# A change to a kernel

A Trainium2 kernel in raw Bass. Each change is traced through the code before it is run; then its result is given, and at the end why.

## The inputs

From the reference program:

~~~python
kernel_name = 'mk_adaln_d1_jaxref_r8_c17eb3'
~~~

The reference program's inputs, by name, type and shape:

~~~text
L0_attn_x: float32 [2, 512, 256]
L0_attn_Wq: float32 [256, 256]
L0_attn_Wk: float32 [256, 256]
L0_attn_Wv: float32 [256, 256]
L0_attn_Wo: float32 [256, 256]
L0_attn_conv_w: float32 [256, 1, 4]
L0_attn_conv_b: float32 [256]
L0_attn_Wig: float32 [256, 256]
L0_attn_big: float32 [256]
L0_attn_Wog: float32 [256, 256]
L0_attn_bog: float32 [256]
L0_attn_Wg: float32 [256, 16]
L0_attn_bg: float32 [16]
L0_attn_vnw: float32 [16]
L0_attn_vnb: float32 [16]
L0_attn_mnw: float32 [16]
L0_attn_mnb: float32 [16]
L0_attn_gnw: float32 [256]
L0_attn_gnb: float32 [256]
L0_attn_ln1w: float32 [256]
L0_attn_ln1b: float32 [256]
L0_attn_ln2w: float32 [256]
L0_attn_ln2b: float32 [256]
L0_attn_Wgate: float32 [256, 1024]
L0_attn_Wval: float32 [256, 1024]
L0_attn_Wout: float32 [1024, 256]
L0_ffn_gate_weight: float32 [16, 256]
L0_ffn_gate_up_weights: float32 [16, 352, 256]
L0_ffn_down_weights: float32 [16, 256, 176]
L0_ffn_shared_gate_up: float32 [704, 256]
L0_ffn_shared_down: float32 [256, 352]
L0_c: float32 [2, 256]
L0_wmod: float32 [256, 1536]
~~~

## The kernel

This version passes the check below. Parts that the changes do not touch are left out, as marked.

~~~python
import concourse.bass as bass
from concourse import mybir
from contextlib import ExitStack
FP32 = mybir.dt.float32
FP32R = mybir.dt.float32r
ALU = mybir.AluOpType
ACT = mybir.ActivationFunctionType
AX = mybir.AxisListType
P = 128
NB = 2
T = 512
C = 256
KC = C // P
NT = T // P
NH, HD = 16, 16
KCONV = 4
PAD = KCONV - 1
FF = 1024
NF = FF // P
NE, FE = 16, 176
NG = NE + 1
HIDDEN = NE * FE + 2 * FE
NM = -(-HIDDEN // P)
WM = 2 * KC * P + C
TOPK = 4
EPS = 1e-5
LN_HALF = -0.6931471805599453
COLS = ["ln1w", "ln1b", "cw0", "cw1", "cw2", "cw3", "cb", "big", "bg", "bog", "gnw", "gnb", "ln2w", "ln2b"]
ONCE = ["vnw", "vnb", "mnw", "mnb"]
NPAR = 2 * len(COLS) + len(ONCE)
MATS = ["q", "k", "ig", "v", "ga", "og", "o"]
LOG_SET, SILU_SET = "natural_log_exp_and_others", "silu_and_others"
LEAD = 8
NQ = NM + LEAD
SLOTS = 4
NCH_FF, NCH_OUT = 4, 2
NR = NE * FE // P
ALL = 2
GATES = 3
ORDER = [NR, NR + 1, *range(6), NR + 2, *range(6, NR)]
def tile_of(q):
    return ORDER[q % NM]
def step_of(b, i):
    return i + LEAD * b
def gated_tile(b, i):
    return tile_of(step_of(b, i)) < NR
def gate_number(b, i):
    return sum(gated_tile(b, j) for j in range(i))
def gate_pieces(t):
    edges = sorted({t * P, (t + 1) * P, *(e * FE for e in range(NE + 1) if t * P < e * FE < (t + 1) * P)})
    return [(a // FE, a - t * P, b - t * P) for a, b in zip(edges, edges[1:])]
TENSOR_PLAN = """
# ... lines 53 to 59 stand in the diff
"""
POOL_PLAN = """
    vcentre wsm.0 wsm.1 wsm.2 wsm.3 wsm.4 wsm.5 wsm.6 chunkhi.0 chunk.0 sqq.0 chunkhi.1 chunk.1 rstd.0.2 rstd.1.0 rstd.1.1 sqq.1 sqk.1 sqv.1 chunkhi.2 chunk.2 rstd.1.2 chunkhi.3 chunk.3 chunkhi.4 chunk.4 chunkhi.5 chunk.5 rstd.0.3 rstd.1.3 elow.0 elow.1 elow.2 elow.3 elow.4 elow.5 elow.6 elow.7
"""
def plan(text):
    for step in text.split():
        name, *args = step.split(".")
        yield name, [int(a) for a in args]
def adaln_block_kernel(nc, x, cT, wmod, par, wsm, wff, wout, wgate, wmoe, sel, mats, out):
    ctx = ExitStack()
    with ctx:
        def sb(name, shape, dt=FP32):
            return ctx.enter_context(nc.sbuf_tensor(name, shape, dt))
        def sem(name):
            return ctx.enter_context(nc.semaphore(name))
        mats_sb = sb("mats_sb", [P, 3, P])
        ident, blk, cen = (mats_sb[:, i, :] for i in range(3))
        par_sb = sb("par_sb", [P, NPAR])
        half = sb("half", [P, NPAR])
        wg_sb = sb("wg_sb", [P, KC, NE])
        cT_sb = sb("cT_sb", [P, KC * NB])
        cs = sb("cs", [P, KC * NB])
        cB = sb("cB", [P, KC * NB, P])
        const = sb("const", [P, 6])
        mod = sb("mod", [P, NB, 3, C])
        modc = sb("modc", [P, 2 * KC, NB])
        gbc = sb("gbc", [P, KC, NB])
        gbtmp = sb("gbtmp", [P, KC, NB])
        gtmp = sb("gtmp", [P, 2, C])
        wsm_hi = sb("wsm_hi", [P, KC, len(MATS) * C], FP32R)
        wsm_lo = sb("wsm_lo", [P, KC, len(MATS) * C], FP32R)
        wff_hi = sb("wff_hi", [P, KC, 2 * FF], FP32R)
        wff_lo = sb("wff_lo", [P, KC, 2 * FF], FP32R)
        wout_hi = sb("wout_hi", [P, NF, C], FP32R)
        wout_lo = sb("wout_lo", [P, NF, C], FP32R)
        stage = sb("stage", [P, 2, 1024])
        wT = sb("wT", [NE, NB, T])
        w_rows = nc.dram_tensor("w_rows", (NB, NE, T), FP32)
# ... lines 98 to 100 left out
        W = [[sb(f"w{b}_{i}", [P, KC, T]) for i in range(7)] for b in range(NB)]
        a_hi = [sb(f"a_hi{b}", [P, KC, T], FP32R) for b in range(NB)]
        a_lo = [sb(f"a_lo{b}", [P, KC, T], FP32R) for b in range(NB)]
        b_hi = [sb(f"b_hi{b}", [P, KC, T], FP32R) for b in range(NB)]
        b_lo = [sb(f"b_lo{b}", [P, KC, T], FP32R) for b in range(NB)]
        st = [sb(f"st{b}", [P, NT, 6]) for b in range(NB)]
        mv = [sb(f"mv{b}", [P, NT, 2]) for b in range(NB)]
        rr = [sb(f"rr{b}", [P, NT]) for b in range(NB)]
        top8 = [sb(f"top8{b}", [P, NT, 8]) for b in range(NB)]
        sc = [sb(f"sc{b}", [P, NT, NE + 4]) for b in range(NB)]
        rep = [sb(f"rep{b}", [P, NT, NE + 4]) for b in range(NB)]
        sums = [sb(f"sums{b}", [P, NT]) for b in range(NB)]
        wres = [sb(f"wres{b}", [P, NT, NE]) for b in range(NB)]
        gate_b = [sb(f"gate_b{b}", [P, GATES, T]) for b in range(NB)]
        PS = [ctx.enter_context(nc.psum_tensor(f"ps{i}", [P, 2, T], FP32)) for i in range(4)]
        PA = lambda b: PS[2 * b]
        PB = lambda b: PS[2 * b + 1]
        H1, CV = PS[2], PS[3]
        tok = lambda ps: ps[:, :, :].rearrange("p a (t c) -> p (a t) c", c=C)
        k_home = [PA(0), W[1][2]]
        v_home = [PB(0), W[1][3]]
        wmod_raw = [W[0][2 + i] for i in range(3)]
        wsm_raw = [W[1][3 + i] for i in range(4)]
        v_raw = wsm_raw[MATS.index("v") // 2][:, :, MATS.index("v") % 2 * C:(MATS.index("v") % 2 + 1) * C]
        def col(name, c=0, of=None):
            j = 2 * COLS.index(name) + c if name in COLS else 2 * len(COLS) + ONCE.index(name)
            return (par_sb if of is None else of)[:, j:j + 1]
        def mat(w, name, k, m):
            o = MATS.index(name) * C + m * P
            return w[:, k, o:o + P]
        f32 = lambda ap: ap.bitcast(FP32)
        def tiles(p):
            return range(NT) if p == ALL else range(2 * p, 2 * p + 2)
        def parts(b, p):
            return 2 * b + p + 1 if p < ALL else 2 * b + 1
        S = {}
        def s(name):
            return S[name]
        for name in (
            "cT_in par_in x_again out_done "
            "cs_ready cB_ready const_ready par_half "
# ... lines 142 to 148 stand in the diff
            "gated out_hi out_lo wo_psum wo_sb tw_psum tw_used var2 rstd2 hn2_ready t2_psum h2_full h2_hi h2_lo "
            "g_psum v2_psum silu_done prod_done hid_hi hid_lo down_done acc_sb tm_psum tm_used "
            "var3 rstd3 hn3_ready t3_psum h3_full h3_lo lg_psum lg_sub exp_done wres_ready wt_psum wt_ready "
            "dve_order act_order pool_order moe_hi moe_ready msum_psum msum_sb msum_dve mt_psum y_ready"
        ).split():
            S[name] = sem(name)
        x_in = [sem(f"x_in{i}") for i in range(NB + 1)]
        wmod_in = [sem(f"wmod_in{i}") for i in range(3)]
        for name in "sqk_ready sqv_ready".split():
            for b in range(NB):
                S[f"{name}{b}"] = sem(f"{name}{b}")
        for name in "mg_psum mu_psum msilu mprod mgated mhi mlo mdown".split():
            for b in range(NB):
                S[f"{name}{b}"] = sem(f"{name}{b}")
        stage_in = [sem(f"stage_in{i}") for i in range(2)]
        wsm_in = [sem(f"wsm_in{i}") for i in range(4)]
        raw_in = [sem(f"raw_in{i}") for i in range(2)]
        w_rows_in = [sem(f"w_rows_in{b}") for b in range(NB)]
        gate_in = [[sem(f"gate_in{b}_{g}") for g in range(GATES)] for b in range(NB)]
        CH = [("ff", i) for i in range(NCH_FF)] + [("out", i) for i in range(NCH_OUT)]
        def chunk(c):
            kind, i = CH[c]
            slot = stage[:, c % 2, :]
            if kind == "ff":
                return (slot.rearrange("p (k n) -> p k n", k=KC), wff_hi[:, :, i * 512:(i + 1) * 512],
                        wff_lo[:, :, i * 512:(i + 1) * 512])
            return (slot.rearrange("p (f n) -> p f n", n=C), wout_hi[:, 4 * i:4 * i + 4, :],
                    wout_lo[:, 4 * i:4 * i + 4, :])
        def raw_slot(j):
            return W[1][4 + j][:, :, :].rearrange("p a n -> p (a n)")[:, 0:WM]
        flat = {id(w): w[:, :, :].rearrange("p k n -> p (k n)") for w in (wsm_hi, wsm_lo)}
        def mw(w, j, o=0, n=WM):
            return flat[id(w)][:, j * WM + o:j * WM + o + n]
        def mgu(w, j, k, which):
            return mw(w, j, (2 * k + which) * P, P)
        def mdn(w, j, m):
            return mw(w, j, 2 * KC * P + m * P, P)
        block = ctx.enter_context(nc.Block())
        @block.sync
        def _(sp):
            def load_wsm(i):
                n = min(2 * C, len(MATS) * C - i * 2 * C)
                sp.dma_start(wsm_raw[i][:, :, 0:n], wsm[:, :, i * 2 * C:i * 2 * C + n]).then_inc(wsm_in[i], 16)
# ... lines 192 to 212 left out
            for n, (kind, i) in enumerate(CH):
# ... lines 214 to 216 left out
                sp.dma_start(chunk(n)[0], src).then_inc(stage_in[n % 2], 16)
            for b in range(NB):
                sp.wait_ge(s("gated"), KC * (b + 1))
# ... lines 220 to 251 left out
        def _(pool):
            n = [0]
            def link(ins):
                ins.then_inc(s("pool_order"), 1)
                n[0] += 1
                pool.wait_ge(s("pool_order"), n[0])
# ... lines 258 to 279 left out
            def square(b, dst, src, given, ready, count, raw):
# ... lines 281 to 285 left out
                for c in range(KC):
                    pool.wait_ge(s(given), count + c + 1)
                    nc.gpsimd.tensor_tensor(W[b][dst][:, c, :], W[b][src][:, c, :], W[b][src][:, c, :],
                                            ALU.mult).then_inc(s(ready), 1)
            on_pool = [args[0] for name, args in plan(POOL_PLAN) if name == "chunkhi"]
            def chunk_high(c):
                pool.wait_ge(stage_in[c % 2], 16 * (c // 2 + 1))
                raw, hi, _ = chunk(c)
                nc.gpsimd.tensor_copy(hi, raw).then_inc(s("chunk_hi_pool"), 1)
            def chunk_low(c):
                raw, hi, lo = chunk(c)
# ... lines 297 to 301 left out
            def rstd(b, i):
                pool.wait_ge(s(f"var{i}"), parts(b, ALL) if i < 2 else b + 1)
                link(nc.gpsimd.tensor_scalar(rr[b][:, :], mv[b][:, :, 1], EPS, None, ALU.add))
                nc.gpsimd.tensor_tensor(rr[b][:, :], rr[b][:, :], const[:, 5:6].broadcast_to([P, NT]),
                                        ALU.pow).then_inc(s("rstd_b1" if i < 2 else f"rstd{i}"), 1)
# ... lines 307 to 309 left out
            steps = {
                "sqq": lambda b: square(b, 4, 1, "q_used", "sqq_ready", KC * b, 4),
                "sqk": lambda b: square(b, 5, 2, "k_used", f"sqk_ready{b}", 0, 6),
                "sqv": lambda b: square(b, 6, 3, "v_used", f"sqv_ready{b}", 0, 7),
                "wsm": wsm_low, "vcentre": centre_v, "chunkhi": chunk_high, "chunk": chunk_low, "rstd": rstd, "elow": moe_low,
# ... lines 315 to 320 left out
        def _(act):
            n = [0]
            loaded = [None]
            def link(ins):
                ins.then_inc(s("act_order"), 1)
                n[0] += 1
                act.wait_ge(s("act_order"), n[0])
# ... lines 328 to 330 left out
                    loaded[0] = name
            eps, tiny, epstiny, lnhalf, one = (const[:, i:i + 1] for i in range(5))
            def rsqrt(out, in_, bias, scale=1.0, bias2=0.0):
                table(LOG_SET)
                link(nc.scalar.activation(out, in_, ACT.Ln, bias=bias, scale=scale))
                return nc.scalar.activation(out, out, ACT.Exp, scale=-0.5, bias=bias2)
            table(SILU_SET)
            act.wait_ge(s("cT_in"), 16)
            nc.scalar.activation(cs[:, :], cT_sb[:, :], ACT.Silu).then_inc(s("cs_ready"), 1)
            act.wait_ge(s("const_ready"), 1)
            table(LOG_SET)
            def to_high_and_full(b, hi, full, ps, scale, bias, ready):
                for c in range(KC):
                    nc.scalar.activation(full(c), ps[:, c, :], ACT.Identity, scale=scale(c), bias=bias(c))
                    nc.scalar.activation(hi[:, c, :], ps[:, c, :], ACT.Identity, scale=scale(c),
                                         bias=bias(c)).then_inc(s(ready), 1)
            def wsm_high(m):
                if MATS[m] == "v":
                    act.wait_ge(s("vcentred"), 1)
                else:
                    act.wait_ge(wsm_in[m // 2], 32 if m // 2 == 3 else 16)
                nc.scalar.activation(wsm_hi[:, :, m * C:(m + 1) * C],
                                     wsm_raw[m // 2][:, :, (m % 2) * C:(m % 2 + 1) * C],
                                     ACT.Copy).then_inc(s("wsm_hi_ready"), 1)
            def shift(b):
                act.wait_ge(s("mod_shift"), b + 1)
                nc.scalar.activation(mod[:, b, 1, :], PB(0)[:, 0, C:2 * C], ACT.Identity, bias=one)
                nc.scalar.activation(mod[:, b, 0, :], PB(0)[:, 0, 0:C], ACT.Copy).then_inc(s("mod_shift_sb"), 1)
            def rstd(b, i, p):
                t = tiles(p)
                act.wait_ge(s(f"var{i}"), parts(b, p))
                rsqrt(rr[b][:, t[0]:t[-1] + 1], mv[b][:, t[0]:t[-1] + 1, 1], eps).then_inc(s(f"rstd{i}"), 1)
            def h1hi(b, c):
                act.wait_ge(s("par_in"), 32)
                act.wait_ge(s("t1_psum"), 3 if b else 2)
                nc.scalar.activation(a_hi[b][:, c, :], H1[:, c, :], ACT.Identity, scale=col("ln1w", c),
                                     bias=col("ln1b", c)).then_inc(s("h1_hi"), 1)
            def h1(b, c):
# ... lines 369 to 374 stand in the diff
            def q(b):
                for m in range(KC):
                    act.wait_ge(s("q_psum"), KC * b + m + 1)
                    nc.scalar.activation(W[b][1][:, m, :], (PB(0) if b == 0 else CV)[:, m, :],
                                         ACT.Copy).then_inc(s("q_used"), 1)
            def k(b):
                for m in range(KC):
                    act.wait_ge(s("k_psum"), KC * b + m + 1)
                    nc.scalar.activation(k_home[b][:, m, :], CV[:, m, :], ACT.Copy).then_inc(s("k_used"), 1)
            def v(b):
                act.wait_ge(s("wsm_ready"), 2)
                for m in range(KC):
                    act.wait_ge(s("v_psum"), KC * b + m + 1)
                    nc.scalar.activation(v_home[b][:, m, :], CV[:, m, :], ACT.Copy).then_inc(s("v_used"), 1)
            def sqk(b):
                if b:
                    act.wait_ge(s("wsm_ready"), 6)
                for c in range(KC):
                    act.wait_ge(s("k_psum"), KC * b + c + 1)
                    nc.scalar.activation(W[b][5][:, c, :], k_home[b][:, c, :], ACT.Square).then_inc(s(f"sqk_ready{b}"), 1)
            def sqv(b):
                if b:
                    act.wait_ge(s("wsm_ready"), 7)
                for c in range(KC):
                    act.wait_ge(s("v_psum"), KC * b + c + 1)
                    nc.scalar.activation(W[b][6][:, c, :], v_home[b][:, c, :], ACT.Square).then_inc(s(f"sqv_ready{b}"), 1)
            def xconv(b):
                table(SILU_SET)
                if b:
                    act.wait_ge(s("v_used"), KC)
                else:
                    act.wait_ge(s("mod_gate_sb"), NB)
                    act.wait_ge(s("modc_ready"), 1)
                for c in range(KC):
                    act.wait_ge(s("conv_ready"), KC * b + c + 1)
                    link(nc.scalar.activation(CV[:, c, :], W[b][0][:, c, :], ACT.Silu))
                    nc.scalar.activation(b_hi[b][:, c, :], CV[:, c, :], ACT.Copy).then_inc(s("x_hi"), 1)
            def tanh_half(b, dst, ps, bias, given, ready):
                table(SILU_SET)
                for c in range(KC):
                    act.wait_ge(s(given), KC * b + c + 1)
                    nc.scalar.activation(dst[:, c, :], ps[:, c, :], ACT.Tanh, scale=0.5,
                                         bias=col(bias, c, of=half)).then_inc(s(ready), 1)
            def ig(b):
                act.wait_ge(s("par_half"), 1)
                tanh_half(b, W[b][0], H1, "big", "ig_psum", "ig_tanh")
            def ga(b):
                act.wait_ge(s("par_half"), 1)
                tanh_half(b, gm[b], CV, "bg", "ga_psum", "ga_tanh")
            def og(b):
                act.wait_ge(s("a1_done"), KC * (b + 1))
                tanh_half(b, W[b][0], CV, "bog", "og_psum", "og_tanh")
            def rk(b):
                table(LOG_SET)
                for c in range(KC):
                    act.wait_ge(s("ssk_psum"), KC * b + c + 1)
                    rsqrt(W[b][5][:, c, :], H1[:, c, :], tiny, scale=float(HD),
                          bias2=lnhalf).then_inc(s("rk_ready"), 1)
            def rv(b):
                table(LOG_SET)
                for c in range(KC):
                    act.wait_ge(s("ssv_psum"), KC * b + c + 1)
                    rsqrt(W[b][6][:, c, :], H1[:, c, :], eps).then_inc(s("rv_ready"), 1)
            def sqm(b):
# ... lines 439 to 441 left out
            def rm(b):
# ... lines 443 to 446 left out
            def sqo(b):
# ... lines 448 to 450 left out
            def ro(b):
# ... lines 452 to 455 left out
            def gated(b):
                for c in range(KC):
                    act.wait_ge(s("gated"), KC * b + c + 1)
                    nc.scalar.activation(a_hi[b][:, c, :], PA(b)[:, c, :], ACT.Copy).then_inc(s("out_hi"), 1)
            def wo(b):
# ... lines 461 to 463 left out
            def h2hi(b, c):
                act.wait_ge(s("t2_psum"), b + 1)
                nc.scalar.activation(b_hi[b][:, c, :], PB(b)[:, c, :], ACT.Identity, scale=col("ln2w", c),
                                     bias=col("ln2b", c)).then_inc(s("h2_hi"), 1)
            def h2(b, c):
                act.wait_ge(s("h2_hi"), KC * b + c + 1)
                nc.scalar.activation(PB(b)[:, c, :], PB(b)[:, c, :], ACT.Identity, scale=col("ln2w", c),
                                     bias=col("ln2b", c)).then_inc(s("h2_full"), 1)
            def silu(b, f):
# ... lines 473 to 476 left out
            def hid(b, f):
# ... lines 478 to 481 left out
                nc.scalar.activation(a_hi[b][:, f % 2, :], W[b][2][:, f % 2, :], ACT.Copy).then_inc(s("hid_hi"), 1)
            def acc(b):
                act.wait_ge(s("h2_lo"), KC * (b + 1))
                act.wait_ge(s("down_done"), (b + 1) * NF)
                for c in range(KC):
                    nc.scalar.activation(W[b][3][:, c, :], PB(b)[:, c, :], ACT.Copy).then_inc(s("acc_sb"), 1)
            def h3(b):
                act.wait_ge(s("modc_ready"), 1)
                act.wait_ge(s("t3_psum"), b + 1)
                to_high_and_full(b, b_hi[b], lambda c: W[b][3][:, c, :], PB(b),
                                 lambda c: modc[:, KC + c, b:b + 1], lambda c: modc[:, c, b:b + 1], "h3_full")
            def exp(b):
                table(LOG_SET)
                act.wait_ge(s("lg_sub"), b + 1)
                nc.scalar.activation(rep[b][:, :, 0:NE], rep[b][:, :, 0:NE], ACT.Exp).then_inc(s("exp_done"), 1)
            def chunk_high(c):
                act.wait_ge(stage_in[c % 2], 16 * (c // 2 + 1))
                raw, hi, _ = chunk(c)
                nc.scalar.activation(hi, raw, ACT.Copy).then_inc(s("chunk_hi"), 1)
            def moe_high(q):
                if q == 0:
                    act.wait_ge(s("wo_psum"), KC * NB)
                act.wait_ge(raw_in[q % 2], 16 * (q // 2 + 1))
                if 0 <= q - SLOTS < NM - 1:
                    act.wait_ge(s("mdown0"), q - SLOTS + 1)
                if q - SLOTS == NM - 1:
                    act.wait_ge(s("msum_psum"), KC)
                if q - SLOTS >= LEAD:
                    act.wait_ge(s("mdown1"), q - SLOTS - LEAD + 1)
                nc.scalar.activation(mw(wsm_hi, q % SLOTS), raw_slot(q % 2), ACT.Copy).then_inc(s("moe_hi"), 1)
            def moe_silu(b, i):
                table(SILU_SET)
                act.wait_ge(s(f"mg_psum{b}"), i + 1)
                nc.scalar.activation(W[b][1][:, i % 2, :], PS[2 * b + 1][:, 0, :], ACT.Silu).then_inc(s(f"msilu{b}"), 1)
            def moe_hid(b, i):
                act.wait_ge(s(f"mgated{b}"), i + 1)
                if i >= 2:
                    act.wait_ge(s(f"mdown{b}"), i - 1)
                nc.scalar.activation(a_hi[b][:, i % 2, :], W[b][3][:, i % 2, :], ACT.Copy).then_inc(s(f"mhi{b}"), 1)
            def moe(b, i):
# ... lines 522 to 528 stand in the diff
                "h3": h3, "exp": exp, "ehigh": lambda b, q: moe_high(q), "esilu": moe_silu, "ehid": moe_hid,
            }
            for name, args in plan(SCALAR_PLAN):
                steps[name](*args)
            def sum_out(b):
                act.wait_ge(s("gbc_ready"), 1)
                act.wait_ge(s("msum_psum"), KC * b + 1)
                nc.scalar.activation(W[b][0][:, 0, :], PS[2 * b][:, 0, :], ACT.Copy,
                                     scale=gbc[:, 0, b:b + 1]).then_inc(s("msum_sb"), 1)
            for q in range(LEAD, NQ):
                if q < NM:
                    moe(0, q)
                if q + 2 < NQ:
                    moe_high(q + 2)
                moe(1, q - LEAD)
                if q == NM:
                    sum_out(0)
            sum_out(1)
        @block.vector
        def _(dve):
            n = [0]
            def done(ins):
                ins.then_inc(s("dve_order"), 1)
                n[0] += 1
                return n[0]
            def link(ins):
                dve.wait_ge(s("dve_order"), done(ins))
            def stats(b, rows, ready, p=ALL):
                for t in tiles(p):
                    at = done(nc.vector.bn_stats(st[b][:, t, :], rows[:, t, :]))
                dve.wait_ge(s("dve_order"), at)
                for t in tiles(p):
                    last = nc.vector.bn_aggr(mv[b][:, t, :], st[b][:, t, :])
                last.then_inc(s(ready), 1)
            def normalise(b, dst, rows, p=ALL):
                for t in tiles(p):
                    last = nc.vector.tensor_scalar(dst[:, t, :], rows[:, t, :], mv[b][:, t, 0:1], rr[b][:, t:t + 1],
                                                   ALU.subtract, ALU.mult)
                return last
# ... lines 568 to 572 left out
            def minus_high(lo, full, hi, c, given, b, ready):
                dve.wait_ge(s(given), KC * b + c + 1)
                nc.vector.tensor_tensor(lo[:, c, :], full, f32(hi[:, c, :]), ALU.subtract).then_inc(s(ready), 1)
# ... lines 576 to 579 left out
            def scaled0(b, p):
# ... lines 581 to 585 left out
                for t in tiles(p):
                    at["scaled", b, p] = done(nc.vector.scalar_tensor_tensor(
                        tok(W[b][1])[:, t, :], tok(W[b][0])[:, t, :], mv[b][:, t, 0:1], mod[:, b, 1, :] if b else PA(0)[:, 0, 0:C],
                        ALU.subtract, ALU.mult))
            def shifted(b, p):
                dve.wait_ge(s("rstd_b1" if b else "rstd0"), 1 if b else p + 1)
                if b == 0:
                    dve.wait_ge(s("mod_shift"), 1)
                dve.wait_ge(s("dve_order"), at["scaled", b, p])
                for t in tiles(p):
                    at["shifted", b, p] = done(nc.vector.scalar_tensor_tensor(
                        hm[b][:, t, :], tok(W[b][1])[:, t, :], rr[b][:, t:t + 1], mod[:, b, 0, :] if b else PA(0)[:, 1, 0:C],
                        ALU.mult, ALU.add))
            def var1(b, p):
                dve.wait_ge(s("dve_order"), at["shifted", b, p])
                stats(b, hm[b], "var1", p)
            def hn1(b, p):
                dve.wait_ge(s("rstd_b1" if b else "rstd1"), 2 if b else p + 1)
                normalise(b, tok(W[b][1]), hm[b], p).then_inc(s("hn_ready"), 1)
            def vsum():
                dve.wait_ge(wsm_in[MATS.index("v") // 2], 16)
                vw = v_raw.rearrange("p k (h d) -> p k h d", d=HD)
                link(nc.vector.tensor_reduce(vmean[:, :].rearrange("p (k h) -> p k h", k=KC), vw, AX.X, ALU.add))
                nc.vector.tensor_scalar(vmean[:, :], vmean[:, :], 1.0 / HD, None, ALU.mult).then_inc(s("vsum_ready"), 1)
            def scaled():
                dve.wait_ge(s("par_in"), 32)
                nc.vector.tensor_scalar(half[:, :], par_sb[:, :], 0.5, None, ALU.mult).then_inc(s("par_half"), 1)
            def modc_():
                dve.wait_ge(s("mod_chan"), 3)
                part = CV[:, 0, 0:3 * KC * NB].rearrange("p (j b) -> p j b", b=NB)
                nc.vector.tensor_copy(modc[:, 0:KC, :], part[:, 0:KC, :])
                at["gbc"] = done(nc.vector.tensor_copy(gbc[:, :, :], part[:, 2 * KC:3 * KC, :]))
                nc.vector.tensor_scalar(modc[:, KC:2 * KC, :], part[:, KC:2 * KC, :], 1.0, None,
                                        ALU.add).then_inc(s("modc_ready"), 1)
            def signed_floor(g, sign):
                link(nc.vector.tensor_scalar(sign, g, 0.0, 2.0, ALU.is_ge, ALU.mult))
                link(nc.vector.tensor_scalar(sign, sign, -1.0, None, ALU.add))
                link(nc.vector.tensor_tensor(g, g, sign, ALU.mult))
                return nc.vector.scalar_tensor_tensor(g, g, 0.25, sign, ALU.max, ALU.mult)
            def gbc_():
# ... lines 626 to 636 stand in the diff
                                                         ALU.mult, ALU.add)
                    if k:
                        link(ins)
                    else:
                        ins.then_inc(s("conv_ready"), 1)
            def xlo(b, c):
                minus_high(b_lo[b], CV[:, c, :], b_hi[b], c, "x_hi", b, "x_lo")
            def a1(b):
                for c in range(KC):
                    dve.wait_ge(s(f"sqk_ready{b}"), c + 1)
                    dve.wait_ge(s("ig_tanh"), KC * b + c + 1)
                    nc.vector.scalar_tensor_tensor(k_home[b][:, c, :], W[b][0][:, c, :], 1.0, k_home[b][:, c, :],
                                                   ALU.add, ALU.mult).then_inc(s("a1_done"), 1)
            def gamma(b):
                dve.wait_ge(s("ga_tanh"), KC * (b + 1))
                nc.vector.tensor_scalar(gm[b][:, :, :], gm[b][:, :, :], 0.5, 0.5,
                                        ALU.mult, ALU.add).then_inc(s("gamma_ready"), 1)
            def modg(b):
                dve.wait_ge(s("mod_gate_sb"), b + 1)
                at["modg", b] = done(signed_floor(mod[:, b, 2, :], gtmp[:, b, :]))
            def uk(b):
                if b == 0:
                    dve.wait_ge(s("mod_shift"), NB)
                for c in range(KC):
                    dve.wait_ge(s("a1_done"), KC * b + c + 1)
                    dve.wait_ge(s("rk_ready"), KC * b + c + 1)
                    at["uk", b, c] = done(nc.vector.tensor_tensor(W[b][2][:, c, :], k_home[b][:, c, :], W[b][5][:, c, :],
                                                                  ALU.mult))
            def uv(b):
                if b == 0:
                    dve.wait_ge(s("mod_gate"), NB)
                    dve.wait_ge(s("mod_chan"), 3)
                for c in range(KC):
                    dve.wait_ge(s("rv_ready"), KC * b + c + 1)
                    at["uv", b, c] = done(nc.vector.scalar_tensor_tensor(
                        v_home[b][:, c, :], v_home[b][:, c, :], col("vnw"), W[b][6][:, c, :], ALU.mult, ALU.mult))
                for c in range(KC):
                    dve.wait_ge(s("dve_order"), at["uv", b, c])
                    dve.wait_ge(s("dve_order"), at["uk", b, c])
                    nc.vector.scalar_tensor_tensor(W[b][3][:, c, :], v_home[b][:, c, :], col("vnb"), W[b][2][:, c, :],
                                                   ALU.add, ALU.mult).then_inc(s("u_ready"), 1)
            def mem(b):
                dve.wait_ge(s("gamma_ready"), b + 1)
                for c in range(KC):
# ... lines 681 to 683 left out
                    nc.vector.tensor_tensor_scan(PB(b)[:, c, :], gm[b][:, c, :], PA(b)[:, c, :], 0.0,
                                                 ALU.mult, ALU.add).then_inc(s("mem_ready"), 1)
            def o1(b):
                at = [0] * KC
                for c in range(KC):
                    dve.wait_ge(s("rm_ready"), KC * b + c + 1)
                    at[c] = done(nc.vector.scalar_tensor_tensor(PB(b)[:, c, :], PB(b)[:, c, :], col("mnw"),
                                                                W[b][5][:, c, :], ALU.mult, ALU.mult))
                    dve.wait_ge(s("dve_order"), at[c])
                    nc.vector.scalar_tensor_tensor(W[b][3][:, c, :], PB(b)[:, c, :], col("mnb"), W[b][1][:, c, :],
                                                   ALU.add, ALU.mult).then_inc(s("o1_ready"), 1)
            def osig(b):
                dve.wait_ge(s("og_tanh"), KC * (b + 1))
                done(nc.vector.tensor_scalar(W[b][0][:, :, :], W[b][0][:, :, :], 0.5, 0.5, ALU.mult, ALU.add))
            def gated(b):
                at = [0] * KC
                for c in range(KC):
                    dve.wait_ge(s("ro_ready"), KC * b + c + 1)
                    at[c] = done(nc.vector.scalar_tensor_tensor(PA(b)[:, c, :], PA(b)[:, c, :], col("gnw", c),
                                                                W[b][6][:, c, :], ALU.mult, ALU.mult))
                    dve.wait_ge(s("dve_order"), at[c])
                    nc.vector.scalar_tensor_tensor(PA(b)[:, c, :], PA(b)[:, c, :], col("gnb", c),
                                                   W[b][0][:, c, :], ALU.add, ALU.mult).then_inc(s("gated"), 1)
            def sqe(b):
                for c in range(KC):
                    dve.wait_ge(s("sqq_ready"), KC * b + c + 1)
                    dve.wait_ge(s("sqo_ready"), KC * b + c + 1)
                    nc.vector.scalar_tensor_tensor(W[b][6][:, c, :], W[b][4][:, c, :], EPS * HD, W[b][6][:, c, :],
                                                   ALU.mult, ALU.add).then_inc(s("sqe_ready"), 1)
            def outlo(b):
                for c in range(KC):
                    minus_high(a_lo[b], PA(b)[:, c, :], a_hi[b], c, "out_hi", b, "out_lo")
            def wo(b):
                dve.wait_ge(s("tw_psum"), b + 1)
                nc.vector.tensor_tensor(hm[b][:, :, :], hm[b][:, :, :], tok(PA(b)), ALU.add).then_inc(s("tw_used"), 1)
# ... lines 719 to 724 left out
            def h2lo(b):
                for c in range(KC):
                    minus_high(b_lo[b], PB(b)[:, c, :], b_hi[b], c, "h2_full", b, "h2_lo")
            def prod(b, f):
# ... lines 729 to 731 left out
                nc.vector.tensor_tensor(W[b][2][:, f % 2, :], W[b][1][:, f % 2, :], PA(b)[:, 1, :],
                                        ALU.mult).then_inc(s("prod_done"), 1)
            def hidlo(b, f):
                i = b * NF + f
                dve.wait_ge(s("hid_hi"), i + 1)
                nc.vector.tensor_tensor(a_lo[b][:, f % 2, :], W[b][2][:, f % 2, :], f32(a_hi[b][:, f % 2, :]),
                                        ALU.subtract).then_inc(s("hid_lo"), 1)
            def sum3(b):
                dve.wait_ge(s("tm_psum"), b + 1)
                nc.vector.tensor_tensor(hm[b][:, :, :], hm[b][:, :, :], tok(PA(b)), ALU.add).then_inc(s("tm_used"), 1)
            def gated3(b):
                dve.wait_ge(s("tm_used"), b + 1)
                dve.wait_ge(s("dve_order"), at["modg", b])
                at["gated3", b] = done(nc.vector.tensor_tensor(hm[b][:, :, :], hm[b][:, :, :], per_token(b, 2),
                                                               ALU.mult))
            def plus_x(b):
                dve.wait_ge(s("x_again"), 16 * (b + 1))
                dve.wait_ge(s("dve_order"), at["gated3", b])
                at["x", b] = done(nc.vector.tensor_tensor(hm[b][:, :, :], hm[b][:, :, :], tok(W[b][0]), ALU.add))
# ... lines 751 to 756 left out
            def h3lo(b):
                for c in range(KC):
                    minus_high(b_lo[b], W[b][3][:, c, :], b_hi[b], c, "h3_full", b, "h3_lo")
# ... lines 760 to 767 left out
            def topk(b):
                dve.wait_ge(s("exp_done"), b + 1)
                link(nc.vector.tensor_reduce(sums[b][:, :], rep[b][:, :, 0:NE], AX.X, ALU.add))
                link(nc.vector.reciprocal(sums[b][:, :], sums[b][:, :]))
                link(nc.vector.tensor_tensor(sc[b][:, :, 0:NE], rep[b][:, :, 0:NE],
                                             sums[b][:, :].unsqueeze(2).broadcast_to([P, NT, NE]), ALU.mult))
# ... lines 774 to 776 left out
                link(nc.vector.tensor_copy(top8[b][:, :, TOPK:8], sc[b][:, :, NE:NE + 4]))
# ... lines 778 to 780 left out
                nc.vector.scalar_tensor_tensor(wres[b][:, :, :], rep[b][:, :, 0:NE], 0.0, sc[b][:, :, 0:NE],
                                               ALU.is_lt, ALU.mult).then_inc(s("wres_ready"), 1)
# ... lines 783 to 785 left out
            def moe_gated(b, i):
# ... lines 787 to 789 left out
                if gated_tile(b, i):
# ... lines 791 to 795 left out
                    nc.vector.tensor_tensor(first[:, j, :], W[b][1][:, j, :], gate_b[b][:, n % GATES, :],
                                            ALU.mult).then_inc(s(f"mprod{b}"), 1)
                    dve.wait_ge(s(f"mprod{b}"), n + 1)
                dve.wait_ge(s(f"mu_psum{b}"), i + 1)
                nc.vector.tensor_tensor(W[b][3][:, j, :], first[:, j, :], up_bank, ALU.mult).then_inc(s(f"mgated{b}"), 1)
            def moe_lo(b, i):
                j = i % 2
                dve.wait_ge(s(f"mhi{b}"), i + 1)
                nc.vector.tensor_tensor(a_lo[b][:, j, :], W[b][3][:, j, :], f32(a_hi[b][:, j, :]),
# ... lines 805 to 808 left out
            steps = {
                "var0": var0, "scaled0": scaled0, "shifted": shifted, "var1": var1, "hn1": hn1, "vsum": vsum, "scaled": scaled, "modc": modc_, "gbc": gbc_,
                "h1lo": h1lo, "conv": conv, "xlo": xlo, "a1": a1, "gamma": gamma, "modg": modg, "uk": uk, "uv": uv, "mem": mem,
                "o1": o1, "osig": osig, "sqe": sqe, "gated": gated, "outlo": outlo, "wo": wo, "var2": var2, "hn2": hn2, "h2lo": h2lo,
# ... lines 813 to 817 left out
            def sum_out(b):
                dve.wait_ge(s("gbc_ready"), 1)
                dve.wait_ge(s("msum_psum"), KC * b + 2)
                nc.vector.tensor_scalar(W[b][0][:, 1, :], PS[2 * b][:, 1, :], gbc[:, 1, b:b + 1], None,
                                        ALU.mult).then_inc(s("msum_dve"), 1)
            def finish(b):
                for t in range(NT):
                    dve.wait_ge(s("mt_psum"), NT // 2 * b + t // 2 + 1)
                    nc.vector.tensor_tensor(hm[b][:, t, :], hm[b][:, t, :], tok(PS[2 * b + 1])[:, t, :],
                                            ALU.add).then_inc(s("y_ready"), 1)
# ... lines 828 to 838 left out
        def _(pe):
# ... lines 840 to 903 left out
            def scale():
# ... lines 905 to 910 left out
            def shift(b):
# ... lines 912 to 920 left out
            def t1(b, p):
# ... lines 922 to 925 left out
                to_channels(H1, tok(W[b][1]), p).then_inc(s("t1_psum"), 1)
            def gate(b):
# ... lines 928 to 941 left out
            def q(b):
# ... lines 943 to 946 left out
                small_high("q", b, CV if b else PB(0), a_hi[b], "h1_hi")
            def qlo(b):
                small_low("q", b, CV if b else PB(0), a_lo[b], "h1_lo", "q_psum")
            def k(b):
                if b:
                    pe.wait_ge(s("q_used"), KC * (b + 1))
                else:
                    pe.wait_ge(s("var1"), parts(0, 1))
                small_high("k", b, CV if b else PA(0), a_hi[b], "h1_hi")
            def klo(b):
                small_low("k", b, CV if b else PA(0), a_lo[b], "h1_lo", "k_psum")
            def v(b):
                if b:
                    pe.wait_ge(s("k_used"), KC * b)
                else:
                    pe.wait_ge(s("q_used"), KC)
                small("v", b, CV if b else PB(0), a_hi[b], a_lo[b], "h1_hi", "h1_lo", "v_psum")
            def ig(b):
                pe.wait_ge(s("conv_ready"), KC * (b + 1))
                pe.wait_ge(s("h1_lo"), KC * (b + 1))
                small_high("ig", b, H1, b_hi[b], "x_hi")
            def iglo(b):
                small_low("ig", b, H1, b_lo[b], "x_lo", "ig_psum")
            def ga(b):
                pe.wait_ge(s("x_lo"), KC * (b + 1))
                small("ga", b, CV, b_hi[b], b_lo[b], "x_hi", "x_lo", "ga_psum")
            def ssk(b):
                for c in range(KC):
                    pe.wait_ge(s("ig_tanh"), KC * b + c + 1)
                    pe.wait_ge(s(f"sqk_ready{b}"), c + 1)
                    mm(H1[:, c, :], blk, W[b][5][:, c, :], start=True, stop=True).then_inc(s("ssk_psum"), 1)
            def og(b):
                pe.wait_ge(s("ga_tanh"), KC * (b + 1))
                small("og", b, CV, b_hi[b], b_lo[b], "x_hi", "x_lo", "og_psum")
            def ssv(b):
                for c in range(KC):
                    pe.wait_ge(s("rk_ready"), KC * b + c + 1)
                    pe.wait_ge(s(f"sqv_ready{b}"), c + 1)
                    mm(H1[:, c, :], blk, W[b][6][:, c, :], start=True, stop=True).then_inc(s("ssv_psum"), 1)
# ... lines 986 to 1004 left out
            def wo(b):
                pe.wait_ge(s("ro_ready"), KC * (b + 1))
                small("o", b, PB(b), a_hi[b], a_lo[b], "out_hi", "out_lo", "wo_psum", by_k=True)
# ... lines 1008 to 1014 left out
            def ff_down(b, f):
                i = b * NF + f
                pe.wait_ge(s("chunk_split"), NCH_FF + 1 + f // 4)
                product(lambda m: PB(b)[:, m, :], lambda k, m: wout_hi[:, f, m * P:(m + 1) * P],
                        lambda k, m: wout_lo[:, f, m * P:(m + 1) * P],
                        [a_hi[b][:, f % 2, :]], [a_lo[b][:, f % 2, :]],
# ... lines 1021 to 1086 left out
            def moe_down(b, i):
                slot, j = step_of(b, i) % SLOTS, i % 2
                pe.wait_ge(s(f"mhi{b}"), i + 1)
                if i == NM - 1:
                    for m in range(KC):
                        mm(PS[2 * b][:, m, :], mdn(wsm_hi, slot, m), a_hi[b][:, j, :], start=False, stop=False)
                        mm(PS[2 * b][:, m, :], mdn(wsm_lo, slot, m), a_hi[b][:, j, :], start=False, stop=False)
                    pe.wait_ge(s(f"mlo{b}"), i + 1)
                    for m in range(KC):
                        mm(PS[2 * b][:, m, :], mdn(wsm_hi, slot, m), a_lo[b][:, j, :], start=False,
                           stop=True).then_inc(s("msum_psum"), 1)
                    return
                for m in range(KC):
                    mm(PS[2 * b][:, m, :], mdn(wsm_hi, slot, m), a_hi[b][:, j, :], start=i == 0, stop=False)
                    mm(PS[2 * b][:, m, :], mdn(wsm_lo, slot, m), a_hi[b][:, j, :], start=False, stop=False)
                pe.wait_ge(s(f"mlo{b}"), i + 1)
                for m in range(KC):
                    last = mm(PS[2 * b][:, m, :], mdn(wsm_hi, slot, m), a_lo[b][:, j, :], start=False, stop=False)
                last.then_inc(s(f"mdown{b}"), 1)
            steps = {
                "warm": warm, "ones": ones, "scale": scale, "shift": shift, "t1": t1, "gate": gate, "chan": chan, "q": q, "qlo": qlo, "k": k, "klo": klo, "v": v,
                "ig": ig, "iglo": iglo, "ga": ga, "ssk": ssk, "og": og, "ssv": ssv, "u": u, "mem": mem, "oc": oc, "vo": vo, "wo": wo, "tw": tw, "t2": t2,
# ... lines 1109 to 1137 left out
def kernel(**inputs):
# ... lines 1139 to 1145 left out
    per_channel = {
        "ln1w": a["attn_ln1w"], "ln1b": a["attn_ln1b"], "cb": a["attn_conv_b"], "big": a["attn_big"],
        "bg": np.repeat(a["attn_bg"], HD), "bog": a["attn_bog"], "gnw": a["attn_gnw"], "gnb": a["attn_gnb"],
        "ln2w": a["attn_ln2w"], "ln2b": a["attn_ln2b"],
        **{f"cw{k}": a["attn_conv_w"][:, 0, k] for k in range(KCONV)},
# ... lines 1151 to 1153 left out
    wsm = rows(np.concatenate([a["attn_Wq"], a["attn_Wk"], a["attn_Wig"], a["attn_Wv"],
# ... lines 1155 to 1160 left out
    gate = np.concatenate([gu[:, :FE].reshape(-1, C), sg[:2 * FE], np.zeros((fill, C), f)])
# ... lines 1162 to 1164 left out
    g = np.stack([gate, up]).reshape(2, NM, P, KC, P).transpose(1, 4, 3, 0, 2).reshape(NM, P, 2 * KC * P)
# ... lines 1166 to 1171 left out
    arrays = {
        "x": a["attn_x"].reshape(NB * T, C),
        "cT": a["c"].T.reshape(KC, P, NB).transpose(1, 0, 2).reshape(P, KC * NB),
        "wmod": rows(a["wmod"]), "par": par, "wsm": wsm, "wff": wff, "wout": wout,
# ... lines 1176 to 1184 left out
~~~

## The check

Each version is built for the chip and then run in the instruction-level simulator with its race detector on. The run must end, and the outputs must be finite and agree with the reference within bounds. A version can fail by a data race, a semaphore race, a deadlock, NaN or inf, wrong values, a read of memory that it has not written, or a refusal by the build. The simulator fills memory that was never written with NaN and refuses most reads of bytes that still belong to an earlier tile.

## Change 1, to the kernel above

~~~diff
--- before.py
+++ after.py
@@ -53,7 +53,7 @@
     warm.2 ones scale shift.0 shift.1 t1.0.0 t1.0.1 k.0 klo.0 q.0 qlo.0 gate.0 gate.1 chan.0 chan.1 chan.2 v.0 ig.0 iglo.0 ga.0 ssk.0 og.0 ssv.0 u.0 mem.0 oc.0 vo.0 wo.0 tw.0 t2.0 t1.1.2 q.1 qlo.1 k.1 klo.1 v.1 ig.1 iglo.1 ga.1 ssk.1 og.1 ssv.1 u.1 mem.1 oc.1 vo.1 wo.1 tw.1 t2.1 up.0.0 down.0.0 up.0.1 down.0.1 up.0.2 down.0.2 up.0.3 down.0.3 up.0.4 down.0.4 up.0.5 down.0.5 up.0.6 down.0.6 up.0.7 down.0.7 tm.0 t3.0 logits.0 wt.0 up.1.0 down.1.0 up.1.1 down.1.1 up.1.2 down.1.2 up.1.3 down.1.3 up.1.4 down.1.4 up.1.5 down.1.5 up.1.6 down.1.6 up.1.7 down.1.7 tm.1 t3.1 logits.1 wt.1 eup.0.0 edown.0.0 eup.0.1 edown.0.1 eup.0.2 edown.0.2 eup.0.3 edown.0.3 eup.0.4 edown.0.4 eup.0.5 edown.0.5 eup.0.6 edown.0.6 eup.0.7
 """
 SCALAR_PLAN = """
-     rstd.0.0.0 rstd.0.0.1 shift.1 rstd.0.1.0 rstd.0.1.1 h1hi.0.0 h1hi.0.1 h1.0.0 h1.0.1 wsm.0 wsm.1 wsm.2 wsm.3 wsm.4 wsm.5 wsm.6  sqk.0 q.0 gate.0 gate.1 sqv.0 xconv.0 ig.0 ga.0 rk.0 og.0 rv.0 sqm.0 rm.0 sqo.0 ro.0 gated.0 wo.0  h2hi.0.0 h2hi.0.1 h2.0.0 h2.0.1 h1hi.1.0 h1hi.1.1 h1.1.0 h1.1.1 q.1 k.1 v.1 xconv.1 ig.1 ga.1 rk.1 og.1 rv.1 sqm.1 rm.1 sqo.1 ro.1 gated.1 wo.1  h2hi.1.0 h2hi.1.1 h2.1.0 h2.1.1    silu.0.0 hid.0.0 silu.0.1 hid.0.1 silu.0.2 hid.0.2 silu.0.3 hid.0.3 silu.0.4 hid.0.4 silu.0.5 hid.0.5 silu.0.6 hid.0.6 silu.0.7 hid.0.7 acc.0 h3.0 exp.0 silu.1.0 hid.1.0 silu.1.1 hid.1.1 silu.1.2 hid.1.2 silu.1.3 hid.1.3 silu.1.4 hid.1.4 silu.1.5 hid.1.5 silu.1.6 hid.1.6 silu.1.7 hid.1.7 acc.1 h3.1 exp.1 ehigh.0.0 ehigh.0.1 ehigh.0.2 esilu.0.0 ehid.0.0 ehigh.0.3 esilu.0.1 ehid.0.1 ehigh.0.4 esilu.0.2 ehid.0.2 ehigh.0.5 esilu.0.3 ehid.0.3 ehigh.0.6 esilu.0.4 ehid.0.4 ehigh.0.7 esilu.0.5 ehid.0.5 ehigh.0.8 esilu.0.6 ehid.0.6 ehigh.0.9 esilu.0.7 ehid.0.7
+     rstd.0.0.0 rstd.0.0.1 shift.1 rstd.0.1.0 rstd.0.1.1 h1hi.0.0 h1hi.0.1 h1.0.0 ct.0.0 h1.0.1 ct.0.1 wsm.0 wsm.1 wsm.2 wsm.3 wsm.4 wsm.5 wsm.6  sqk.0 q.0 gate.0 gate.1 sqv.0 xconv.0 ig.0 ga.0 rk.0 og.0 rv.0 sqm.0 rm.0 sqo.0 ro.0 gated.0 wo.0  h2hi.0.0 h2hi.0.1 h2.0.0 h2.0.1 h1hi.1.0 h1hi.1.1 h1.1.0 ct.1.0 h1.1.1 ct.1.1 q.1 k.1 v.1 xconv.1 ig.1 ga.1 rk.1 og.1 rv.1 sqm.1 rm.1 sqo.1 ro.1 gated.1 wo.1  h2hi.1.0 h2hi.1.1 h2.1.0 h2.1.1    silu.0.0 hid.0.0 silu.0.1 hid.0.1 silu.0.2 hid.0.2 silu.0.3 hid.0.3 silu.0.4 hid.0.4 silu.0.5 hid.0.5 silu.0.6 hid.0.6 silu.0.7 hid.0.7 acc.0 h3.0 exp.0 silu.1.0 hid.1.0 silu.1.1 hid.1.1 silu.1.2 hid.1.2 silu.1.3 hid.1.3 silu.1.4 hid.1.4 silu.1.5 hid.1.5 silu.1.6 hid.1.6 silu.1.7 hid.1.7 acc.1 h3.1 exp.1 ehigh.0.0 ehigh.0.1 ehigh.0.2 esilu.0.0 ehid.0.0 ehigh.0.3 esilu.0.1 ehid.0.1 ehigh.0.4 esilu.0.2 ehid.0.2 ehigh.0.5 esilu.0.3 ehid.0.3 ehigh.0.6 esilu.0.4 ehid.0.4 ehigh.0.7 esilu.0.5 ehid.0.5 ehigh.0.8 esilu.0.6 ehid.0.6 ehigh.0.9 esilu.0.7 ehid.0.7
 """
 VECTOR_PLAN = """
     var0.0.0 var0.0.1 scaled0.0.0 scaled0.0.1 shifted.0.0 shifted.0.1 var1.0.0 var1.0.1 hn1.0.0 hn1.0.1 scaled vsum conv.0.0 h1lo.0.0 h1lo.0.1 conv.0.1 modc xlo.0.0 xlo.0.1 a1.0 gamma.0 uk.0 uv.0 mem.0 o1.0 osig.0 sqe.0 gated.0 outlo.0 wo.0 var2.0 hn2.0 h2lo.0 var0.1.2 scaled0.1.2 shifted.1.2 var1.1.2 hn1.1.2 conv.1.0 h1lo.1.0 h1lo.1.1 conv.1.1 xlo.1.0 xlo.1.1 a1.1 gamma.1 uk.1 uv.1 mem.1 o1.1 osig.1 sqe.1 gated.1 outlo.1 wo.1 var2.1 hn2.1 h2lo.1 gbc modg.0 modg.1 prod.0.0 hidlo.0.0 prod.0.1 hidlo.0.1 prod.0.2 hidlo.0.2 prod.0.3 hidlo.0.3 prod.0.4 hidlo.0.4 prod.0.5 hidlo.0.5 prod.0.6 hidlo.0.6 prod.0.7 hidlo.0.7 sum3.0 gated3.0 plus_x.0 var3.0 hn3.0 h3lo.0 lgsub.0 topk.0 wt.0 prod.1.0 hidlo.1.0 prod.1.1 hidlo.1.1 prod.1.2 hidlo.1.2 prod.1.3 hidlo.1.3 prod.1.4 hidlo.1.4 prod.1.5 hidlo.1.5 prod.1.6 hidlo.1.6 prod.1.7 hidlo.1.7 sum3.1 gated3.1 plus_x.1 var3.1 hn3.1 h3lo.1 lgsub.1 topk.1 wt.1 egated.0.0 elo.0.0 egated.0.1 elo.0.1 egated.0.2 elo.0.2 egated.0.3 elo.0.3 egated.0.4 elo.0.4 egated.0.5 elo.0.5 egated.0.6 elo.0.6 egated.0.7 elo.0.7
@@ -142,7 +142,7 @@
             "mod_scale mod_shift mod_shift_sb mod_gate mod_gate_sb mod_chan modc_ready gbc_ready "
             "wsm_hi_ready vsum_ready vcentred wsm_ready chunk_hi chunk_hi_pool chunk_split "
             "var0 var1 rstd0 rstd1 rstd_b1 hn_ready t1_psum h1_hi h1_full h1_lo "
-            "q_psum q_used sqq_ready k_psum k_used v_psum v_used conv_ready x_hi x_lo "
+            "q_psum q_used sqq_ready k_psum k_used v_psum v_used conv_ready conv_first x_hi x_lo "
             "ig_psum ig_tanh ga_psum ga_tanh og_psum og_tanh a1_done gamma_ready "
             "ssk_psum rk_ready ssv_psum rv_ready u_ready uc_psum mem_ready "
             "sqm_ready ssm_psum rm_ready o1_ready oc_psum sqo_ready sqe_ready vo_psum ro_ready "
@@ -369,6 +369,10 @@
                 act.wait_ge(s("h1_hi"), KC * b + c + 1)
                 nc.scalar.activation(H1[:, c, :], H1[:, c, :], ACT.Identity, scale=col("ln1w", c),
                                      bias=col("ln1b", c)).then_inc(s("h1_full"), 1)
+            def first_tap(b, c):
+                act.wait_ge(s("h1_full"), KC * b + c + 1)
+                nc.scalar.activation(W[b][0][:, c, :], H1[:, c, :], ACT.Identity, scale=col(f"cw{PAD}", c),
+                                     bias=col("cb", c)).then_inc(s("conv_first"), 1)
             def gate(b):
                 act.wait_ge(s("mod_gate"), b + 1)
                 nc.scalar.activation(mod[:, b, 2, :], CV[:, b, 0:C], ACT.Copy).then_inc(s("mod_gate_sb"), 1)
@@ -522,7 +526,7 @@
                 moe_silu(b, i)
                 moe_hid(b, i)
             steps = {
-                "wsm": wsm_high, "chunk": chunk_high, "shift": shift, "h1": h1, "h1hi": h1hi, "h2hi": h2hi, "gate": gate, "q": q, "k": k,
+                "wsm": wsm_high, "chunk": chunk_high, "shift": shift, "h1": h1, "ct": first_tap, "h1hi": h1hi, "h2hi": h2hi, "gate": gate, "q": q, "k": k,
                 "xconv": xconv, "v": v, "ig": ig, "ga": ga, "og": og, "rk": rk, "rv": rv, "sqm": sqm, "rm": rm,
                 "rstd": rstd, "sqk": sqk, "sqv": sqv,
                 "sqo": sqo, "ro": ro, "gated": gated, "wo": wo, "h2": h2, "silu": silu, "hid": hid, "acc": acc,
@@ -626,11 +630,10 @@
                 dve.wait_ge(s("dve_order"), at["gbc"])
                 signed_floor(gbc[:, :, :], gbtmp[:, :, :]).then_inc(s("gbc_ready"), 1)
             def h1lo(b, c):
-                minus_high(a_lo[b], H1[:, c, :], a_hi[b], c, "h1_full", b, "h1_lo")
+                minus_high(a_lo[b], H1[:, c, :], a_hi[b], c, "conv_first", b, "h1_lo")
             def conv(b, c):
                 acc_ = W[b][0][:, c, :]
-                dve.wait_ge(s("h1_full"), KC * b + c + 1)
-                link(nc.vector.tensor_scalar(acc_, H1[:, c, :], col(f"cw{PAD}", c), col("cb", c), ALU.mult, ALU.add))
+                dve.wait_ge(s("conv_first"), KC * b + c + 1)
                 for k in range(PAD - 1, -1, -1):
                     j = PAD - k
                     ins = nc.vector.scalar_tensor_tensor(acc_[:, j:T], H1[:, c, 0:T - j], col(f"cw{k}", c), acc_[:, j:T],
~~~

### Trace

1. Hunks in diff order.
 - SCALAR_PLAN: `ct.b.c` is inserted directly after each `h1.b.c`, for b = 0, 1 and c = 0, 1. Nothing else in that plan moves.
 - Semaphore list: a new name `conv_first`.
 - ScalarE: new `first_tap(b, c)`. It waits `h1_full`, reads `H1[:, c, :]` (PS[2], one 2 KiB bank per c) and two `par_sb` columns, writes `W[b][0][:, c, :]`, and increments `conv_first`.
 - ScalarE steps: `"ct": first_tap`.
 - VectorE: `h1lo` waits `conv_first` instead of `h1_full`. `conv` loses its first `tensor_scalar` and that op's `link`, and waits `conv_first`.

2. Names and parsing. `plan` splits `ct.0.0` into "ct" and [0, 0], and the loop calls `steps[name](*args)`, so `first_tap(0, 0)` runs. `s("conv_first")` is found, because the name is in the string that fills `S`. `col(f"cw{PAD}", c)` has PAD = 3, and "cw3" and "cb" are both in COLS. The visible sems outside the long string number about 45. The printed string lines hold roughly a hundred names, so one more stays below the 256 on the core, of which some are reserved. Closed.

3. Legality of the new ACTIVATE. Source PSUM fp32 [128, 512], destination SBUF fp32 [128, 512], `scale` and `bias` are [128, 1] SBUF columns. The Trainium skill states that scale and bias may be per-partition pointers and that ScalarE reads PSUM. `Identity` takes no new table: the skill calls copy/identity filler functions that are in every set. The value is cw3·h1 + cb in fp32, the same formula as the removed op with at most a rounding difference (one fma). Closed.

4. Are the parameters written before the read? `h1hi` runs earlier on ScalarE and has `act.wait_ge(s("par_in"), 32)`. On VectorE, "scaled" waits `par_in` 32 before `conv.0.0`, so the remaining taps' columns are ordered too. Closed.

5. Counts of `h1_full` and the ScalarE read-after-write. `h1(0,0)` raises it to 1, and `ct.0.0` waits KC·0+0+1 = 1. `h1(0,1)` raises it to 2, and `ct.0.1` waits 2. For b = 1 the pairs are 3/3 and 4/4. Each `ct` waits on the completion of the `h1` that rewrites `H1[:, c, :]` in place, so it reads finished data. The wait is on the same queue after the producer, so it cannot block.

6. Counts of `conv_first`. Increments: ct.0.0→1, ct.0.1→2, ct.1.0→3, ct.1.1→4, all from one strict-FIFO engine.
 VectorE order for b = 0 is `conv.0.0` (wait 1), `h1lo.0.0` (`minus_high` waits KC·0+0+1 = 1), `h1lo.0.1` (2), `conv.0.1` (2). For b = 1 it is 3, 3, 4, 4. No other code increments it, and nothing clears it in the printed lines. A wait at n can only be met after the nth tap, so no semaphore ambiguity exists.

7. Does `h1lo` lose an ordering by dropping `h1_full`? It reads `H1[:, c, :]` and `f32(a_hi[b][:, c, :])`. `conv_first` at 2b+c+1 follows `ct`, which waited `h1_full`, and `h1` waited `h1_hi` at 2b+c+1. Both sources are complete. Closed.

8. PSUM bank question: can ScalarE's added read of H1 overlap a VectorE access? The skill says any two engines on one bank and quadrant collide, read against read included. Had `h1lo` kept `h1_full`, it could have read bank c beside `ct`. It waits `conv_first`, and so does `conv`, so VectorE touches bank c only after `ct.b.c` completes. While VectorE is in bank 0 for `conv.0.0`, ScalarE is in bank 1 for `h1.0.1` or `ct.0.1`: a different bank. `h1hi.0.1` precedes both on ScalarE and also uses bank 1.
 Against TensorE: the next writer of H1 is `ig`, which waits `conv_ready` at KC·(b+1) and `h1_lo` at KC·(b+1). `conv_ready` 2 follows `conv_first` 2, so both taps have finished reading. Closed.

9. Who still reads the old contents of `W[b][0]`, the loaded x, when ScalarE overwrites it? Formerly the overwriter was VectorE itself, so its own earlier reads were easier to order. The readers are `scaled0` (`tok(W[b][0])[:, t, :]`) and, in elided lines, `var0`.
 Each `scaled0` has `done`, and `shifted` waits `dve_order` at `at["scaled", b, p]`. `var1` waits `at["shifted", b, p]`. `stats` waits its `bn_stats` ops and increments `var1`.
 For b = 0, ScalarE's `rstd.0.1.p` waits `var1` at `parts(0, p)` = 1 and then 2 before its own later `ct`. Thus `ct.0.0` is ordered after both halves of `scaled0`, on one engine.
 For b = 1, `rstd.1.1` sits on GpSimd and waits `var1` at `parts(1, ALL)` = 3. `hn1` waits `rstd_b1` at 2 and increments `hn_ready`. `h1hi.1.0` waits `t1_psum` 3, raised by `t1`, which transposes `tok(W[1][1])`. The wait inside `t1` is in the elided lines 922 to 925, but its operand is exactly what `hn1` writes. Independently, the ScalarE data cannot be right without that chain in the passing code. Since `scaled0.1.2` precedes `shifted` by a `dve_order` wait, the chain covers it.

10. Could an access to `W[b][0]` by another engine have been ordered only by VectorE's earlier waits? The x load is waited before `scaled0`, and step 9 carries that through. `wmod_raw` is W[0][2..4], `wsm_raw` is W[1][3..6], `raw_slot` is W[1][4..5], and the printed squares write indices 4, 5 and 6. Index 0 is none of those. "scaled" and "vsum", the VectorE steps between `hn1` and `conv`, wait only `par_in` and `wsm_in`, which concern other buffers, and the `dve_order` of `vsum`'s own `link`. Later writers of `W[b][0]`, such as `ig` tanh, follow `ig_psum`, which follows `ig`'s wait on `conv_ready`. The tensor `x_again` refills is read by `plus_x` much later, and SP waits `gated`. The lines of `hm` and `gm` are left out, but `hm` holds live data across `conv` in the passing code, so it cannot share index 0.

11. The taps by hand. k = 2: j = 1, `acc_[:, 1:512]` += h1[0:511]·cw2, then `link`. k = 1: j = 2, then `link`. k = 0: j = 3, increments `conv_ready`. The first reads `acc_` after `conv_first`, so the missing `link` is replaced by a cross-engine wait. Columns 0 to 2 keep the tap values as before. `xconv` waits `conv_ready`, which follows `conv_first`, so its read of columns 0 to 2 is ordered as well.

12. Does the removed `link` shift any stored count? `done` returns the live `n[0]`, and every `at[...]` stores that value, so all later waits move with it. The two remaining links in each `conv` still drain earlier counted ops. Closed.

13. Deadlock. ScalarE's new wait is met by its own predecessor. VectorE's waits depend on ScalarE's prefix: `h1hi`, `h1`, `ct`, placed before `wsm.*` for b = 0 and before `q.1` for b = 1. In that prefix `shift.1` and the `rstd` steps need VectorE only up to `var1`, earlier than `conv`. `h1hi.1.0` needs `hn1.1.2`, also earlier than `conv.1.0`. No cycle.

14. Forecast. No fault is found. The riskiest new access is ScalarE's overwrite of x in `W[b][0]`, closed by `shifted`'s `dve_order` wait on `at["scaled", b, p]` and the `var1` chain. The bank risk on H1 is closed by moving `h1lo` to `conv_first`. A pass is expected, with a small remainder for the elided lines of `t1`.

Verdict before the run: it passes the check (chance of passing: 94 in 100).

### Result

The version passed the check.

## Why change 1 passed

A near version failed with a data race:

~~~text
PsumBankConflict: PSUM bank conflict (core 0): DVE READ(ps2) and the earlier Activation READ(ps2) both use PSUM bank 5, partitions 0-31, and nothing orders them: the earlier instruction is Activation instruction #17 and engine DVE is only synchronized with Activation instructions through #16.
Prior Instruction I-489 : ACT Activation wait:S[h1_full]>=2 out=[dt.float32@w0_0_set+512:[[1024, 128], [1, 512]]] in=[dt.float32@ps2_set+512:[[1024, 128], [1, 512]], dt.float32@par_sb_set+13:[[32, 128], [1, 1]], dt.float32@par_sb_set+11:[[32, 128], [1, 1]], 0] func=ActivationFunctionType.Identity  update:S[conv_first]++1
[cut]
~~~

From that version to this one:

~~~diff
--- before.py
+++ after.py
@@ -631,5 +631,5 @@
                 signed_floor(gbc[:, :, :], gbtmp[:, :, :]).then_inc(s("gbc_ready"), 1)
             def h1lo(b, c):
-                minus_high(a_lo[b], H1[:, c, :], a_hi[b], c, "h1_full", b, "h1_lo")
+                minus_high(a_lo[b], H1[:, c, :], a_hi[b], c, "conv_first", b, "h1_lo")
             def conv(b, c):
                 acc_ = W[b][0][:, c, :]
~~~

The change gives ScalarE one more pass over each H1 bank: `first_tap` reads `H1[:, c, :]` after `h1` has rewritten it. The easiest place to break is VectorE's `h1lo`, which reads the same bank.

The near version kept `"h1_full"` in `h1lo`. That semaphore rises when `h1` ends, before `ct` has read the bank. The message shows the result: a DVE read of ps2 against an Activation read that waits `h1_full>=2` and updates `conv_first`. That is `ct.0.1` on c = 1, bank 5, partitions 0-31. In the b = 0 plan `h1lo.0.1` precedes `conv.0.1`, so no `conv_first` wait for c = 1 had yet run on VectorE. The part of the message shown does not print the DVE instruction, but the repair changes only the wait of `h1lo`, and bank 5 is c = 1, so it is `h1lo.0.1`.

The deciding rule is stated by the message and by the Trainium skill's PSUM page: two engines on one bank and quadrant collide, reads against reads included. Here `h1lo` waits `conv_first` at KC·b + c + 1, which only the finished tap raises, and `conv` waits the same count. `conv_first` also implies `h1_full`, so the data order is kept.

In the kernel before the change, VectorE itself ran the first tap, so `h1_full` was enough.

On a chip. No chip run of this version is shown, and a pass in the simulator leaves that open.

The trace in hindsight. The forecast was right. Step 8 decided it: it names `h1lo` under `h1_full` reading bank c beside `ct`, which is the near version's fault, and closes it with `conv_first`. Step 6's counts recompute: 1, 2 for b = 0 and 3, 4 for b = 1.

Step 9 rested partly on a guess: for b = 1 the wait inside `t1` is left out, and "the ScalarE data cannot be right without that chain" leans on the passing code. The pass settles that doubt for the simulator. Step 10 rested on left-out lines for `hm` and `gm`, and step 2's semaphore total is an estimate.

To carry over. When a read of a PSUM bank moves to another engine, recheck every other engine's access to that bank, reads included, and make each one that comes after the moved read wait, directly or through a chain, on the moved read's completion rather than only on the producer's.
